# A change to a kernel

A Trainium2 kernel in Tile for eight cores. Each change is traced through the code before it is run; then its result is given, and at the end why.

## The inputs

From the reference program:

~~~python
kernel_name = 'mk_seq_postln_d1_jaxref_r4_87d275'
~~~

The reference program's inputs, by name, type and shape, before any split over the cores:

~~~text
L0_attn_u: bfloat16 [2, 2048, 512]
L0_attn_W_in: bfloat16 [2184, 512]
L0_attn_conv_w: bfloat16 [1152, 4]
L0_attn_conv_b: bfloat16 [1152]
L0_attn_dt_bias: bfloat16 [8]
L0_attn_A_log: bfloat16 [8]
L0_attn_D: bfloat16 [8]
L0_attn_norm_w: bfloat16 [1024]
L0_attn_W_out: bfloat16 [512, 1024]
L0_ffn_W_up: bfloat16 [2048, 512]
L0_ffn_W_gate: bfloat16 [2048, 512]
L0_ffn_W_down: bfloat16 [512, 2048]
~~~

## The kernel

This version passes the check below. Lines that stand in the diff are not repeated here, as marked.

~~~python
import numpy as np
import ml_dtypes
import concourse.bass as bass
import concourse.tile as tile
from concourse import mybir
from concourse.kernels.custom_comms.mesh import tile_mesh_allgather_device
BF = mybir.dt.bfloat16
F32 = mybir.dt.float32
ACT = mybir.ActivationFunctionType
ALU = mybir.AluOpType
GROUPS = [list(range(8))]
ALL8 = ("core_a", "core_b", "hbm")
def input_shard_spec():
    return {
        "L0_attn_u": ("core_a", None, None),
        "L0_attn_W_out": (None, ALL8),
        "L0_attn_norm_w": (ALL8,),
        "L0_ffn_W_up": (ALL8, None),
        "L0_ffn_W_gate": (ALL8, None),
        "L0_ffn_W_down": (None, ALL8),
    }
def _tables():
    i = np.arange(128)
    ident = np.eye(128)
    tri_gt = (i[:, None] > i[None, :]) * 1.0
    tri_le = (i[:, None] <= i[None, :]) * 1.0
    ones = np.ones((128, 128))
    dup_b = ((i[:, None] < 64) & (i[:, None] == i[None, :] % 64)) * 1.0
    dup_c = ((i[:, None] >= 64) & (i[:, None] - 64 == i[None, :] % 64)) * 1.0
    cst = np.concatenate([ident, tri_gt, tri_le, ones, dup_b, dup_c], axis=1)
# ... lines 31 to 42 stand in the diff
    win = ins["L0_attn_W_in"]
# ... lines 44 to 55 stand in the diff
        cp = es.enter_context(tc.tile_pool(name="cp", bufs=1))
        wk = es.enter_context(tc.tile_pool(name="wk", bufs=2))
        pp = es.enter_context(tc.tile_pool(name="pp", bufs=6, space=bass.MemoryType.PSUM))
        ps = es.enter_context(tc.tile_pool(name="ps", bufs=2, space=bass.MemoryType.PSUM))
        def big(shape=(128, 512), dt=F32, name="pbig"):
            return pp.tile(list(shape), dt, tag="big", name=name)
        def small(shape, dt=F32, name="psml"):
            return ps.tile(list(shape), dt, tag="sml", name=name)
        def ct(shape, dt, name, tag=None):
# ... lines 65 to 96 stand in the diff
            for w in range(2):
                nc.gpsimd.dma_start(
                    out=cb_bc[half * 64:half * 64 + 64, w:w + 1],
                    in_=cbv[1024 + w * 64:1088 + w * 64][:, None],
# ... lines 101 to 162 stand in the diff
        mxd = ct([128, 4, 8], F32, "mxd")
        nc.vector.tensor_scalar(mxd[:], xdt[:], 0.0, None, op0=ALU.max)
# ... lines 165 to 183 stand in the diff
        nc.vector.tensor_copy(dec[64:128, :, :], ewp[64:128, 1, :, :, 1])
        pd = ct([128, 5, 4], F32, "pd")
# ... lines 186 to 265 stand in the diff
                for i in range(4):
                    for k in range(4):
                        nc.tensor.matmul(
                            pm[:, i * 128:(i + 1) * 128],
                            xT[:, hf * 4 + i, 1 + k + c * 128:129 + k + c * 128],
                            dg[:, hf * 4 + i, k, :],
                            start=False, stop=(k == 3 and i == 3),
                        )
# ... lines 274 to 286 stand in the diff
                nc.tensor.matmul(pS[o:o + 64, h // 2, :], Bw[:, c, h, :], xtok[:, c, h * 128:(h + 1) * 128], start=True, stop=True)
            dst = Tt[:, 0:512].rearrange("p (g q) -> p g q", g=4) if c == 3 else Pl[:, c + 1, :, :]
            if c == 0:
                nc.vector.tensor_copy(dst, pS[:])
# ... lines 291 to 354 stand in the diff
            nc.vector.bn_aggr(mv[:], st[:])
            rs = wk.tile([128, 1], F32, name="rs", tag="rs")
# ... lines 357 to 398 stand in the diff
~~~

## The check

Each version is built for the chip and then run in the instruction-level simulator with its race detector on. The run must end, and the outputs must be finite and agree with the reference within bounds. A version can fail by a data race, a semaphore race, a deadlock, NaN or inf, wrong values, a read of memory that it has not written, or a refusal by the build. The simulator fills memory that was never written with NaN and refuses most reads of bytes that still belong to an earlier tile. Tile gives a tile its slot at its first write; tiles of one tag take their slots in the order in which the code first writes them, while other ready work may be reordered; a deadlock over slots is found when the kernel is built.

## Change 1, to the kernel above

~~~diff
--- before.py
+++ after.py
@@ -31,12 +31,16 @@
     per = np.zeros((8, 128, 32), np.float32)
     for r in range(8):
         per[r, :, 0] = 1.0 if r % 4 else 0.0
-        for j in range(8):
-            m = 1.0 if (j // 4 == r // 4 and j < r) else 0.0
-            per[r, :, 1 + j] = m
-            per[r, :, 9 + j] = 1.0 - m
+        for j in range(3):
+            m = 1.0 if j < r % 4 else 0.0
+            per[r, :, 4 + 4 * j:8 + 4 * j] = m
+            per[r, :, 16 + 4 * j:20 + 4 * j] = 1.0 - m
     return cst.astype(ml_dtypes.bfloat16), per
+NWARM = 9
 def kernel(tc, ins, outs):
+    with tc.manual_schedule():
+        _kernel(tc, ins, outs)
+def _kernel(tc, ins, outs):
     nc = tc.nc
     out = outs[0]
     u_d = ins["L0_attn_u"]
@@ -44,12 +48,6 @@
     cst_np, per_np = _tables()
     cst_d = nc.inline_tensor(cst_np, name="cst_tab")
     per_d = nc.inline_tensor(per_np, name="per_tab")
-    pid_sp = nc.sync.partition_id()
-    q_sp = nc.sync.snap((pid_sp & 3) * 512)
-    h_sp = nc.sync.snap(((pid_sp + 3) & 3) * 512 + 496)
-    pid_g = nc.gpsimd.partition_id()
-    pid_a = nc.scalar.partition_id()
-    q_a = nc.scalar.snap((pid_a & 3) * 512)
     u2 = u_d.rearrange("b l d -> (b l) d")
     from contextlib import ExitStack
     with ExitStack() as es:
@@ -65,32 +63,41 @@
             return cp.tile(list(shape), dt, name=name, tag=tag or name)
         uT = ct([128, 4, 512], BF, "uT")
         uTh = ct([128, 4, 16], BF, "uTh")
-        wTd = ct([128, 4, 16], BF, "wTd")
-        wTb = ct([128, 4, 128], BF, "wTb")
+        wTb = ct([128, 4, 144], BF, "wTb")
         wTx = ct([128, 4, 1024], BF, "wTx", "t_wTx")
         wTz = ct([128, 4, 1024], BF, "wTz", "t_wTz")
-        nc.sync.dma_start_transpose(uT[:], u2[bass.ds(q_sp, 512), :])
-        nc.sync.dma_start_transpose(wTd[:], win[2168:2184, :])
-        nc.sync.dma_start_transpose(wTb[:], win[2048:2176, :])
-        nc.sync.dma_start_transpose(uTh[:], u2[bass.ds(h_sp, 16), :])
+        pid_a = nc.scalar.partition_id()
+        q_a = nc.scalar.snap((pid_a & 3) * 512)
+        h_a = nc.scalar.snap(((pid_a + 3) & 3) * 512 + 496)
+        nc.sync.dma_start_transpose(wTb[:], win[2040:2184, :])
+        nc.scalar.dma_start_transpose(uT[:], u2[bass.ds(q_a, 512), :])
         for q in range(4):
             nc.sync.dma_start_transpose(wTx[:, :, q * 256:(q + 1) * 256], win[1024 + q * 256:1280 + q * 256, :])
+        nc.scalar.dma_start_transpose(uTh[:], u2[bass.ds(h_a, 16), :])
         for q in range(4):
             nc.sync.dma_start_transpose(wTz[:, :, q * 256:(q + 1) * 256], win[q * 256:256 + q * 256, :])
         cst = ct([128, 6, 128], BF, "cst")
-        nc.scalar.dma_start(out=cst[:], in_=cst_d[:, :].rearrange("p (a b) -> p a b", a=6))
+        nc.gpsimd.dma_start(out=cst[:], in_=cst_d[:, :].rearrange("p (a b) -> p a b", a=6))
         ident, tri_gt, tri_le, ones = cst[:, 0, :], cst[:, 1, :], cst[:, 2, :], cst[:, 3, :]
         dup_b, dup_c = cst[:, 4, :], cst[:, 5, :]
+        cw = ct([128, 9, 4], BF, "cw")
+        nc.gpsimd.dma_start(out=cw[:], in_=ins["L0_attn_conv_w"].rearrange("(a p) k -> p a k", p=128))
         rows = ct([128, 24], BF, "rows")
         nc.gpsimd.dma_start(out=rows[:, 0:8], in_=ins["L0_attn_dt_bias"][None, :].to_broadcast([128, 8]))
         nc.gpsimd.dma_start(out=rows[:, 8:16], in_=ins["L0_attn_A_log"][None, :].to_broadcast([128, 8]))
         nc.gpsimd.dma_start(out=rows[:, 16:24], in_=ins["L0_attn_D"][None, :].to_broadcast([128, 8]))
+        pid_g = nc.gpsimd.partition_id()
         per = ct([128, 32], F32, "per")
         nc.gpsimd.dma_start(out=per[:], in_=per_d[bass.ds(pid_g, 1), :, :].rearrange("o p f -> (o p) f"))
-        cw = ct([128, 9, 4], BF, "cw")
-        nc.scalar.dma_start(out=cw[:], in_=ins["L0_attn_conv_w"].rearrange("(a p) k -> p a k", p=128))
+        wun = ct([128, 2, 512], BF, "wun")
+        wgn = ct([128, 2, 512], BF, "wgn")
+        wdn = ct([128, 4, 256], BF, "wdn")
+        won = ct([128, 4, 128], BF, "won")
+        nc.scalar.dma_start(out=wun[:], in_=ins["L0_ffn_W_up"].rearrange("(a p) d -> p a d", p=128))
+        nc.scalar.dma_start(out=wgn[:], in_=ins["L0_ffn_W_gate"].rearrange("(a p) d -> p a d", p=128))
+        nc.scalar.dma_start(out=wdn[:], in_=ins["L0_ffn_W_down"].rearrange("(a p) d -> p a d", p=128))
         cb_row = ct([1, 1152], BF, "cb_row")
-        nc.scalar.dma_start(out=cb_row[:], in_=ins["L0_attn_conv_b"][None, :])
+        nc.gpsimd.dma_start(out=cb_row[:], in_=ins["L0_attn_conv_b"][None, :])
         cb_bc = ct([128, 2], BF, "cb_bc")
         cbv = ins["L0_attn_conv_b"]
         for half in range(2):
@@ -101,62 +108,53 @@
                 )
         nw = ct([128, 1], BF, "nw")
         nc.gpsimd.dma_start(out=nw[:], in_=ins["L0_attn_norm_w"][:, None])
-        wun = ct([128, 2, 512], BF, "wun")
-        wgn = ct([128, 2, 512], BF, "wgn")
-        wdn = ct([128, 4, 256], BF, "wdn")
-        won = ct([128, 4, 128], BF, "won")
-        nc.scalar.dma_start(out=wun[:], in_=ins["L0_ffn_W_up"].rearrange("(a p) d -> p a d", p=128))
-        nc.scalar.dma_start(out=wgn[:], in_=ins["L0_ffn_W_gate"].rearrange("(a p) d -> p a d", p=128))
-        nc.scalar.dma_start(out=wdn[:], in_=ins["L0_ffn_W_down"].rearrange("(a p) d -> p a d", p=128))
-        nc.scalar.dma_start(out=won[:], in_=ins["L0_attn_W_out"].rearrange("(a p) d -> p a d", p=128))
+        nc.gpsimd.dma_start(out=won[:], in_=ins["L0_attn_W_out"].rearrange("(a p) d -> p a d", p=128))
         un = ct([128, 4, 512], BF, "un")
-        nc.scalar.dma_start(out=un[:], in_=u2[bass.ds(q_a, 512), :].rearrange("(a p) d -> p a d", p=128))
+        wrm = ct([128, 512], BF, "wrm", "Gm")
+        nc.vector.memset(wrm[:], 0.0)
+        onesf = ct([128, 128], F32, "onesf")
+        nc.vector.memset(onesf[:], 1.0)
+        pwm = big(name="pwm")
+        for _ in range(NWARM):
+            nc.tensor.matmul(pwm[:], wrm[:, 0:128], wrm[:], start=True, stop=True)
+        pid_v = nc.vector.partition_id()
+        b_v = nc.vector.snap(pid_v & 4)
+        cwf = ct([128, 9, 4], F32, "cwf")
+        nc.vector.tensor_copy(cwf[:], cw[:])
+        tgf = ct([128, 128], F32, "tgf")
+        nc.vector.tensor_copy(tgf[:], tri_gt)
         rf = ct([128, 24], F32, "rf")
         nc.vector.tensor_copy(rf[:], rows[:])
         negA = ct([128, 8], F32, "negA")
         nc.scalar.activation(negA[:], rf[:, 8:16], ACT.Exp)
-        nc.vector.tensor_scalar(negA[:], negA[:], -1.0, None, op0=ALU.mult)
-        cwf = ct([128, 9, 4], F32, "cwf")
-        nc.vector.tensor_copy(cwf[:], cw[:])
-        cbf = ct([128, 2], F32, "cbf")
-        nc.vector.tensor_copy(cbf[:], cb_bc[:])
-        nwf = ct([128, 1], F32, "nwf")
-        nc.vector.tensor_copy(nwf[:], nw[:])
-        asum = ct([128, 3], F32, "asum")
-        junk = wk.tile([128, 1024], BF, name="junk", tag="junk")
-        for i, t in enumerate((wun, wgn, wdn)):
-            nc.scalar.activation(junk[:], t[:].rearrange("p a b -> p (a b)"), ACT.Abs, accum_out=asum[:, i:i + 1])
-        onesf = ct([128, 128], F32, "onesf")
-        nc.vector.memset(onesf[:], 1.0)
-        ps_s = small([1, 3], name="ps_s")
-        nc.tensor.matmul(ps_s[:], onesf[:, 0:1], asum[:], start=True, stop=True)
-        srow = ct([1, 8], F32, "srow")
-        nc.vector.memset(srow[:], 0.0)
-        nc.vector.tensor_copy(srow[:, 0:3], ps_s[:])
-        wug = ct([128, 2, 4, 256], BF, "wug")
-        wds = ct([128, 2, 512], BF, "wds")
-        wos = ct([128, 512], BF, "wos")
-        for w, t in enumerate((wun, wgn)):
-            pt = big([128, 4, 256], BF, "pt")
-            for k in range(4):
-                for a in range(2):
-                    nc.tensor.transpose(pt[:, k, a * 128:(a + 1) * 128], t[:, a, k * 128:(k + 1) * 128], ident)
-            nc.vector.tensor_copy(wug[:, w, :, :], pt[:])
-        pt = big([128, 2, 512], BF, "pt")
-        for a in range(2):
-            for k in range(4):
-                nc.tensor.transpose(pt[:, a, k * 128:(k + 1) * 128], wdn[:, k, a * 128:(a + 1) * 128], ident)
-        nc.vector.tensor_copy(wds[:], pt[:])
-        pt = big([128, 512], BF, "pt")
+        dg = ct([128, 8, 4, 128], BF, "dg")
+        dgb = ct([128, 4, 128], BF, "dgb")
+        dgc = ct([128, 4, 128], BF, "dgc")
         for k in range(4):
-            nc.tensor.transpose(pt[:, k * 128:(k + 1) * 128], won[:, k, :], ident)
-        nc.vector.tensor_scalar(wos[:], pt[:], nwf[:], None, op0=ALU.mult)
+            nc.vector.tensor_scalar(dgb[:, k, :], dup_b, cwf[:, 8, k:k + 1], None, op0=ALU.mult)
+            nc.vector.tensor_scalar(dgc[:, k, :], dup_c, cwf[:, 8, k:k + 1], None, op0=ALU.mult)
+        def pool_dg(i):
+            for k in range(4):
+                nc.gpsimd.tensor_scalar(dg[:, i, k, :], ident, cwf[:, i, k:k + 1], 1.0, op0=ALU.mult, op1=ALU.mult)
+        for i in range(5):
+            pool_dg(i)
         mhalf = ct([128, 4], F32, "mhalf")
         nc.gpsimd.memset(mhalf[:], -0.5)
+        xT = ct([128, 9, 516], BF, "xT", "t_xT")
         ps_dt = small([128, 4, 8], name="ps_dt")
         for c in range(4):
             for k in range(4):
-                nc.tensor.matmul(ps_dt[:, c, :], uT[:, k, c * 128:(c + 1) * 128], wTd[:, k, 8:16], start=k == 0, stop=k == 3)
+                nc.tensor.matmul(ps_dt[:, c, :], uT[:, k, c * 128:(c + 1) * 128], wTb[:, k, 136:144], start=k == 0, stop=k == 3)
+        ps_h = small([128, 9, 4], name="ps_h")
+        def inproj(i):
+            w, o = (wTb, 8) if i == 8 else (wTx, i * 128)
+            pm = big(name="pm")
+            for k in range(4):
+                nc.tensor.matmul(pm[:], w[:, k, o:o + 128], uT[:, k, :], start=k == 0, stop=k == 3)
+            for k in range(4):
+                nc.tensor.matmul(ps_h[:, i, :], w[:, k, o:o + 128], uTh[:, k, 12:16], start=k == 0, stop=k == 3)
+            return pm
+        pm8 = inproj(8)
         xdt = ct([128, 4, 8], F32, "xdt")
         nc.vector.tensor_tensor(xdt[:], ps_dt[:], rf[:, None, 0:8].to_broadcast([128, 4, 8]), ALU.add)
         axdt = ct([128, 4, 8], F32, "axdt")
@@ -165,19 +163,86 @@
         nc.vector.scalar_tensor_tensor(axdt[:], xdt[:], 0.0, mxd[:], op0=ALU.min, op1=ALU.subtract)
         nc.scalar.activation(axdt[:], axdt[:], ACT.Exp)
         nc.scalar.activation(axdt[:], axdt[:], ACT.Ln, bias=1.0)
+        nc.vector.tensor_copy(xT[:, 8, 4:516], pm8[:])
+        nc.vector.tensor_scalar(xT[:, 8, 0:4], ps_h[:, 8, :], per[:, 0:1], None, op0=ALU.mult)
+        pms = [inproj(0), inproj(1)]
         dt = ct([128, 4, 8], F32, "dt")
         nc.vector.tensor_tensor(dt[:], mxd[:], axdt[:], ALU.add)
         dA = ct([128, 4, 8], F32, "dA")
-        nc.vector.tensor_tensor(dA[:], dt[:], negA[:, None, :].to_broadcast([128, 4, 8]), ALU.mult)
-        tgf = ct([128, 128], F32, "tgf")
-        nc.vector.tensor_copy(tgf[:], tri_gt)
+        nc.vector.scalar_tensor_tensor(dA[:], dt[:], -1.0, negA[:, None, :].to_broadcast([128, 4, 8]), op0=ALU.mult, op1=ALU.mult)
+        rts = []
+        def build_rt(c):
+            rt = wk.tile([128, 8, 128], BF, name="rt", tag="rt")
+            for h in range(8):
+                nc.vector.tensor_scalar(rt[:, h, :], tri_le, dA[:, c, h:h + 1], None, op0=ALU.mult)
+            return rt
+        rt = build_rt(0)
         ps_w = small([128, 2, 32], name="ps_w")
         nc.tensor.matmul(ps_w[:, 0, :], tgf[:], dA[:].rearrange("p c h -> p (c h)"), start=True, stop=True)
         nc.tensor.matmul(ps_w[:, 1, :], onesf[:], dA[:].rearrange("p c h -> p (c h)"), start=True, stop=True)
         ew = ct([128, 2, 4, 8], F32, "ew")
         nc.scalar.activation(ew[:].rearrange("p a c h -> p (a c h)"), ps_w[:].rearrange("p a c -> p (a c)"), ACT.Exp)
+        for i in (0, 1):
+            nc.scalar.copy(xT[:, i, 4:516], pms[i][:])
+        asum = ct([128, 3], F32, "asum")
+        junk = wk.tile([128, 1024], BF, name="junk", tag="junk")
+        L = ct([128, 4, 8, 128], BF, "L", "t_L")
+        ec = ct([128, 4, 4, 128], BF, "ec")
+        for c in range(4):
+            pls = []
+            for g in range(2):
+                pl = big([128, 4, 128], name="pl")
+                nc.tensor.matmul(pl[:], tri_gt, rt[:, g * 4:(g + 1) * 4, :], start=True, stop=True)
+                pls.append(pl)
+            rtp = rt[:].rearrange("p (g e) s -> p g e s", e=2)
+            pe = big([128, 4, 128], name="pe")
+            nc.tensor.matmul(pe[0:64], ones[:, 0:64], rtp[:, :, 0, :], start=True, stop=True)
+            nc.tensor.matmul(pe[64:128], ones[:, 0:64], rtp[:, :, 1, :], start=True, stop=True)
+            if c < 3:
+                rt = build_rt(c + 1)
+                for i in (2 + 2 * c, 3 + 2 * c):
+                    pm = inproj(i)
+                    nc.vector.tensor_copy(xT[:, i, 4:516], pm[:])
+            for g in range(2):
+                nc.scalar.activation(L[:, c, g * 4:(g + 1) * 4, :], pls[g][:], ACT.Exp)
+            nc.scalar.activation(ec[:, c, :, :], pe[:], ACT.Exp)
+            if c < 3:
+                t = (wun, wgn, wdn)[c]
+                nc.scalar.activation(junk[:], t[:].rearrange("p a b -> p (a b)"), ACT.Abs, accum_out=asum[:, c:c + 1])
+        nc.vector.tensor_scalar(xT[:, 0:8, 0:4], ps_h[:, 0:8, :], per[:, 0:1], None, op0=ALU.mult)
         wv = ct([128, 4, 8], F32, "wv")
         nc.vector.tensor_tensor(wv[:], ew[:, 0, :, :], dt[:], ALU.mult)
+        gate = ct([128, 16], F32, "gate")
+        nc.vector.tensor_copy(gate[:, 0:4], wTx[:, 0, 0:1024:256])
+        nc.vector.tensor_copy(gate[:, 4:8], wTz[:, 0, 0:1024:256])
+        nc.vector.tensor_copy(gate[:, 8:9], uTh[:, 0, 0:1])
+        nc.vector.tensor_copy(gate[:, 9:10], uT[:, 0, 0:1])
+        nc.vector.tensor_copy(gate[:, 10:11], wTb[:, 0, 0:1])
+        sall = ct([8, 8], F32, "sall")
+        nc.vector.tensor_copy(sall[:], gate[0:8, 4:12])
+        srow = ct([1, 8], F32, "srow")
+        nc.vector.tensor_copy(srow[:], gate[0:1, 3:11])
+        ps_s = small([1, 3], name="ps_s")
+        nc.tensor.matmul(ps_s[:], onesf[:, 0:1], asum[:], start=True, stop=True)
+        nc.vector.tensor_copy(srow[:, 0:3], ps_s[:])
+        tile_mesh_allgather_device(tc, sall[:], srow[:], "R p f -> S (R p) f", replica_groups=GROUPS)
+        nc.scalar.dma_start(out=un[:], in_=u2[bass.ds(q_a, 512), :].rearrange("(a p) d -> p a d", p=128))
+        cbf = ct([128, 2], F32, "cbf")
+        nc.vector.tensor_copy(cbf[:], cb_bc[:])
+        BT = ct([128, 512], BF, "BT")
+        CT = ct([128, 512], BF, "CT")
+        for w, (dd, o) in enumerate(((dgb, BT), (dgc, CT))):
+            pm = big(name="pm")
+            for k in range(4):
+                nc.tensor.matmul(pm[:], dd[:, k, :], xT[:, 8, 1 + k:513 + k], start=k == 0, stop=k == 3)
+            nc.scalar.activation(o[:], pm[:], ACT.Silu, bias=cbf[:, w:w + 1])
+        Btok = ct([128, 4, 64], BF, "Btok")
+        pm = big([128, 4, 64], name="pm")
+        for c in range(4):
+            nc.tensor.matmul(pm[:, c, :], ones[0:1, :], cb_row[:, 1024:1088], start=True, stop=False)
+            for k in range(4):
+                nc.tensor.matmul(pm[:, c, :], xT[:, 8, 1 + k + c * 128:129 + k + c * 128], dgb[:, k, 0:64], start=False, stop=k == 3)
+        nc.scalar.activation(Btok[:], pm[:], ACT.Silu)
         dec = ct([128, 4, 4], F32, "dec")
         ewp = ew[:].rearrange("p a c (g e) -> p a c g e", e=2)
         nc.vector.tensor_copy(dec[0:64, :, :], ewp[0:64, 1, :, :, 0])
@@ -186,80 +251,17 @@
         nc.vector.memset(pd[:, 0, :], 1.0)
         for c in range(4):
             nc.vector.tensor_tensor(pd[:, c + 1, :], pd[:, c, :], dec[:, c, :], ALU.mult)
-        L = ct([128, 4, 8, 128], BF, "L")
-        ec = ct([128, 4, 4, 128], BF, "ec")
-        for c in range(4):
-            rt = wk.tile([128, 8, 128], BF, name="rt", tag="rt")
-            for h in range(8):
-                nc.vector.tensor_scalar(rt[:, h, :], tri_le, dA[:, c, h:h + 1], None, op0=ALU.mult)
-            for g in range(2):
-                pl = big([128, 4, 128], name="pl")
-                nc.tensor.matmul(pl[:], tri_gt, rt[:, g * 4:(g + 1) * 4, :], start=True, stop=True)
-                nc.scalar.activation(L[:, c, g * 4:(g + 1) * 4, :], pl[:], ACT.Exp)
-            rtp = rt[:].rearrange("p (g e) s -> p g e s", e=2)
-            pe = big([128, 4, 128], name="pe")
-            nc.tensor.matmul(pe[0:64], ones[:, 0:64], rtp[:, :, 0, :], start=True, stop=True)
-            nc.tensor.matmul(pe[64:128], ones[:, 0:64], rtp[:, :, 1, :], start=True, stop=True)
-            nc.scalar.activation(ec[:, c, :, :], pe[:], ACT.Exp)
-        sall = ct([8, 8], F32, "sall")
-        tile_mesh_allgather_device(tc, sall[:], srow[:], "R p f -> S (R p) f", replica_groups=GROUPS)
-        ps_sc = small([128, 3], name="ps_sc")
-        nc.tensor.matmul(ps_sc[:], onesf[0:8, :], sall[:, 0:3], start=True, stop=True)
-        sc = ct([128, 3], F32, "sc")
-        nc.vector.tensor_scalar(sc[:], ps_sc[:], 1.0 / (2048 * 512), 1e-8, op0=ALU.mult, op1=ALU.add)
-        isc = ct([128, 3], F32, "isc")
-        nc.vector.reciprocal(isc[:], sc[:])
-        sgd = ct([128, 1], F32, "sgd")
-        nc.vector.tensor_tensor(sgd[:], sc[:, 1:2], sc[:, 2:3], ALU.mult)
-        for i, v in enumerate((wug[:, 0, :, :].rearrange("p a b -> p (a b)"), wug[:, 1, :, :].rearrange("p a b -> p (a b)"), wds[:].rearrange("p a b -> p (a b)"))):
-            nc.vector.tensor_scalar(v, v, isc[:, i:i + 1], 192.0, op0=ALU.mult, op1=ALU.add)
-            nc.vector.tensor_scalar(v, v, 192.0, 1.0, op0=ALU.subtract, op1=ALU.min)
-            nc.vector.tensor_scalar(v, v, -1.0, None, op0=ALU.max)
-        wo_all = ct([128, 8, 512], BF, "wo_all")
-        tile_mesh_allgather_device(tc, wo_all[:], wos[:], "R p f -> S p R f", replica_groups=GROUPS)
-        wug_all = ct([128, 8, 2, 4, 256], BF, "wug_all", "big32")
-        tile_mesh_allgather_device(
-            tc, wug_all[:].rearrange("p r a b c -> p r (a b c)"), wug[:].rearrange("p a b c -> p (a b c)"), "R p f -> S p R f", replica_groups=GROUPS)
-        xT = ct([128, 9, 516], BF, "xT", "t_xT")
-        ps_h = small([128, 9, 4], name="ps_h")
-        for i in range(9):
-            w = wTb if i == 8 else wTx
-            o = 0 if i == 8 else i * 128
-            pm = big(name="pm")
-            for k in range(4):
-                nc.tensor.matmul(pm[:], w[:, k, o:o + 128], uT[:, k, :], start=k == 0, stop=k == 3)
-            for k in range(4):
-                nc.tensor.matmul(ps_h[:, i, :], w[:, k, o:o + 128], uTh[:, k, 12:16], start=k == 0, stop=k == 3)
-            if i % 2:
-                nc.scalar.copy(xT[:, i, 4:516], pm[:])
-            else:
-                nc.vector.tensor_copy(xT[:, i, 4:516], pm[:])
-        nc.vector.tensor_scalar(xT[:, :, 0:4], ps_h[:], per[:, 0:1], None, op0=ALU.mult)
-        dg = ct([128, 8, 4, 128], BF, "dg")
-        for i in range(8):
-            for k in range(4):
-                nc.gpsimd.tensor_scalar(dg[:, i, k, :], ident, cwf[:, i, k:k + 1], None, op0=ALU.mult)
-        dgb = ct([128, 4, 128], BF, "dgb")
-        dgc = ct([128, 4, 128], BF, "dgc")
-        for k in range(4):
-            nc.gpsimd.tensor_scalar(dgb[:, k, :], dup_b, cwf[:, 8, k:k + 1], None, op0=ALU.mult)
-            nc.gpsimd.tensor_scalar(dgc[:, k, :], dup_c, cwf[:, 8, k:k + 1], None, op0=ALU.mult)
-        BT = ct([128, 512], BF, "BT")
-        CT = ct([128, 512], BF, "CT")
-        for w, (dd, o) in enumerate(((dgb, BT), (dgc, CT))):
-            pm = big(name="pm")
-            for k in range(4):
-                nc.tensor.matmul(pm[:], dd[:, k, :], xT[:, 8, 1 + k:513 + k], start=k == 0, stop=k == 3)
-            nc.scalar.activation(o[:], pm[:], ACT.Silu, bias=cbf[:, w:w + 1])
-        Btok = ct([128, 4, 64], BF, "Btok")
-        pm = big([128, 4, 64], name="pm")
-        for c in range(4):
-            nc.tensor.matmul(pm[:, c, :], ones[0:1, :], cb_row[:, 1024:1088], start=True, stop=False)
-            for k in range(4):
-                nc.tensor.matmul(pm[:, c, :], xT[:, 8, 1 + k + c * 128:129 + k + c * 128], dgb[:, k, 0:64], start=False, stop=k == 3)
-        nc.scalar.activation(Btok[:], pm[:], ACT.Silu)
-        xtok = ct([128, 4, 1024], BF, "xtok")
-        for c in range(4):
+        Bw = ct([128, 4, 8, 64], BF, "Bw")
+        for c in range(4):
+            nc.vector.tensor_tensor(
+                Bw[:, c, :, :],
+                Btok[:, c, None, :].to_broadcast([128, 8, 64]),
+                wv[:, c, :, None].to_broadcast([128, 8, 64]),
+                ALU.mult)
+        for i in range(5, 8):
+            pool_dg(i)
+        xtok = ct([128, 4, 1024], BF, "xtok", "t_xtok")
+        def conv_x(c):
             for hf in range(2):
                 pm = big(name="pm")
                 nc.tensor.matmul(pm[:], ones[0:1, :], cb_row[:, hf * 512:(hf + 1) * 512], start=True, stop=False)
@@ -274,13 +276,8 @@
                 nc.scalar.activation(xtok[:, c, hf * 512:(hf + 1) * 512], pm[:], ACT.Silu)
         Pl = ct([128, 4, 4, 128], BF, "Pl")
         Tt = ct([128, 516], BF, "Tt")
-        Bw = ct([128, 4, 8, 64], BF, "Bw")
-        for c in range(4):
-            nc.vector.tensor_tensor(
-                Bw[:, c, :, :],
-                Btok[:, c, None, :].to_broadcast([128, 8, 64]),
-                wv[:, c, :, None].to_broadcast([128, 8, 64]),
-                ALU.mult)
+        nc.vector.tensor_copy(Tt[:, 512:516], pd[:, 4, :])
+        def state(c):
             pS = big([128, 4, 128], name="pS")
             for h in range(8):
                 o = (h % 2) * 64
@@ -291,64 +288,133 @@
             else:
                 for g in range(4):
                     nc.vector.scalar_tensor_tensor(dst[:, g, :], Pl[:, c, g, :], dec[:, c, g:g + 1], pS[:, g, :], op0=ALU.mult, op1=ALU.add)
-        nc.vector.tensor_copy(Tt[:, 512:516], pd[:, 4, :])
-        Tall = ct([128, 8, 516], BF, "Tall")
+        def make_M(c):
+            for h in range(8):
+                nc.vector.scalar_tensor_tensor(L[:, c, h, :], L[:, c, h, :], dt[:, c, h:h + 1], Gm[:, c, :], op0=ALU.mult, op1=ALU.mult)
+            nc.vector.tensor_tensor(ec[:, c, :, :], ec[:, c, :, :], CT[:, None, c * 128:(c + 1) * 128].to_broadcast([128, 4, 128]), ALU.mult)
+        conv_x(0)
+        pG = big([128, 4, 128], name="pG")
+        for c in range(4):
+            nc.tensor.matmul(pG[:, c, :], BT[0:64, c * 128:(c + 1) * 128], CT[0:64, c * 128:(c + 1) * 128], start=True, stop=True)
+        Gm = ct([128, 4, 128], BF, "Gm")
+        nc.vector.tensor_tensor(Gm[:], pG[:], tri_le[:, None, :].to_broadcast([128, 4, 128]), ALU.mult)
+        make_M(0)
+        wug = ct([128, 2, 4, 256], BF, "wug")
+        wds = ct([128, 2, 512], BF, "wds")
+        wos = ct([128, 512], BF, "wos")
+        ps_sc = small([128, 3], name="ps_sc")
+        nc.tensor.matmul(ps_sc[:], onesf[0:8, :], sall[:, 0:3], start=True, stop=True)
+        sc = ct([128, 3], F32, "sc")
+        nc.vector.tensor_scalar(sc[:], ps_sc[:], 1.0 / (2048 * 512), 1e-8, op0=ALU.mult, op1=ALU.add)
+        isc = ct([128, 3], F32, "isc")
+        nc.vector.reciprocal(isc[:], sc[:])
+        sgd = ct([128, 1], F32, "sgd")
+        nc.vector.tensor_tensor(sgd[:], sc[:, 1:2], sc[:, 2:3], ALU.mult)
+        c192 = ct([128, 1], F32, "c192")
+        nc.vector.memset(c192[:], 192.0)
+        nwf = ct([128, 1], F32, "nwf")
+        nc.vector.tensor_copy(nwf[:], nw[:])
+        pt = big([128, 512], BF, "pt")
+        for k in range(4):
+            nc.tensor.transpose(pt[:, k * 128:(k + 1) * 128], won[:, k, :], ident)
+        nc.vector.tensor_scalar(wos[:], pt[:], nwf[:], None, op0=ALU.mult)
+        wo_all = ct([128, 8, 512], BF, "wo_all")
+        tile_mesh_allgather_device(tc, wo_all[:], wos[:], "R p f -> S p R f", replica_groups=GROUPS)
+        def tern(v):
+            nc.vector.tensor_scalar(v, v, 193.0, 191.0, op0=ALU.min, op1=ALU.max)
+            nc.vector.tensor_scalar(v, v, 192.0, None, op0=ALU.subtract)
+        conv_x(1)
+        for w, t in enumerate((wun, wgn)):
+            pt = big([128, 4, 256], BF, "pt")
+            for k in range(4):
+                for a in range(2):
+                    nc.tensor.transpose(pt[:, k, a * 128:(a + 1) * 128], t[:, a, k * 128:(k + 1) * 128], ident)
+            nc.scalar.activation(wug[:, w, :, :], pt[:], ACT.Identity, bias=c192[:], scale=isc[:, w:w + 1])
+        for w in range(2):
+            tern(wug[:, w, :, :].rearrange("p a b -> p (a b)"))
+        wug_all = ct([128, 8, 2, 4, 256], BF, "wug_all")
+        tile_mesh_allgather_device(
+            tc, wug_all[:].rearrange("p r a b c -> p r (a b c)"), wug[:].rearrange("p a b c -> p (a b c)"), "R p f -> S p R f", replica_groups=GROUPS)
+        state(0)
+        conv_x(2)
+        state(1)
+        pt = big([128, 2, 512], BF, "pt")
+        for a in range(2):
+            for k in range(4):
+                nc.tensor.transpose(pt[:, a, k * 128:(k + 1) * 128], wdn[:, k, a * 128:(a + 1) * 128], ident)
+        nc.scalar.activation(wds[:], pt[:], ACT.Identity, bias=c192[:], scale=isc[:, 2:3])
+        make_M(1)
+        conv_x(3)
+        state(2)
+        tern(wds[:].rearrange("p a b -> p (a b)"))
+        zs = ct([128, 8, 512], BF, "zs", "t_zs")
+        def zproj(i):
+            pm = big(name="pm")
+            for k in range(4):
+                nc.tensor.matmul(pm[:], wTz[:, k, i * 128:(i + 1) * 128], uT[:, k, :], start=k == 0, stop=k == 3)
+            nc.scalar.activation(zs[:, i, :], pm[:], ACT.Silu)
+        zproj(0)
+        state(3)
+        Tall = ct([128, 8, 516], BF, "Tall", "t_Tall")
         tile_mesh_allgather_device(tc, Tall[:], Tt[:], "R p f -> S p R f", replica_groups=GROUPS)
         wd_all = ct([128, 8, 2, 512], BF, "wd_all")
         tile_mesh_allgather_device(
             tc, wd_all[:].rearrange("p r a b -> p r (a b)"), wds[:].rearrange("p a b -> p (a b)"), "R p f -> S p R f", replica_groups=GROUPS)
-        zs = ct([128, 8, 512], BF, "zs")
-        for i in range(8):
-            pm = big(name="pm")
-            for k in range(4):
-                nc.tensor.matmul(pm[:], wTz[:, k, i * 128:(i + 1) * 128], uT[:, k, :], start=k == 0, stop=k == 3)
-            nc.scalar.activation(zs[:, i, :], pm[:], ACT.Silu)
-        pG = big([128, 4, 128], name="pG")
-        for c in range(4):
-            nc.tensor.matmul(pG[:, c, :], BT[0:64, c * 128:(c + 1) * 128], CT[0:64, c * 128:(c + 1) * 128], start=True, stop=True)
-        Gm = ct([128, 4, 128], BF, "Gm")
-        nc.vector.tensor_tensor(Gm[:], pG[:], tri_le[:, None, :].to_broadcast([128, 4, 128]), ALU.mult)
-        for c in range(4):
-            for h in range(8):
-                nc.vector.scalar_tensor_tensor(L[:, c, h, :], L[:, c, h, :], dt[:, c, h:h + 1], Gm[:, c, :], op0=ALU.mult, op1=ALU.mult)
-            nc.vector.tensor_tensor(ec[:, c, :, :], ec[:, c, :, :], CT[:, None, c * 128:(c + 1) * 128].to_broadcast([128, 4, 128]), ALU.mult)
+        for i in range(1, 8):
+            zproj(i)
+        make_M(2)
+        make_M(3)
         DI = ct([128, 8, 128], BF, "DI")
         for h in range(8):
-            nc.gpsimd.tensor_scalar(DI[:, h, :], ident, rf[:, 16 + h:17 + h], None, op0=ALU.mult)
-        gk = ct([128, 8, 4], F32, "gk")
-        for j in range(7):
-            nc.vector.tensor_scalar(gk[:, j, :], Tall[:, j, 512:516], per[:, 1 + j:2 + j], per[:, 9 + j:10 + j], op0=ALU.mult, op1=ALU.add)
+            nc.vector.tensor_scalar(DI[:, h, :], ident, rf[:, 16 + h:17 + h], None, op0=ALU.mult)
+        Tv = Tall[:, bass.ds(b_v, 3), :]
+        gk = ct([128, 3, 4], F32, "gk")
+        mm = per[:, 4:16].rearrange("p (j g) -> p j g", j=3)
+        om = per[:, 16:28].rearrange("p (j g) -> p j g", j=3)
+        nc.vector.tensor_tensor(gk[:], Tv[:, :, 512:516], mm, ALU.mult)
+        nc.vector.tensor_tensor(gk[:], gk[:], om, ALU.add)
+        cf = ct([128, 3, 4], F32, "cf")
+        nc.vector.tensor_copy(cf[:, 2, :], mm[:, 2, :])
+        nc.vector.tensor_tensor(cf[:, 1, :], gk[:, 2, :], mm[:, 1, :], ALU.mult)
+        nc.vector.tensor_tensor(cf[:, 0, :], gk[:, 1, :], gk[:, 2, :], ALU.mult)
+        nc.vector.tensor_tensor(cf[:, 0, :], cf[:, 0, :], mm[:, 0, :], ALU.mult)
         Pin = ct([128, 4, 128], F32, "Pin")
-        nc.vector.memset(Pin[:], 0.0)
-        for j in range(7):
-            tmpT = wk.tile([128, 512], BF, name="tmpT", tag="tmpT")
-            nc.vector.tensor_scalar(tmpT[:], Tall[:, j, 0:512], per[:, 1 + j:2 + j], None, op0=ALU.mult)
+        for j in range(3):
             for g in range(4):
-                nc.vector.scalar_tensor_tensor(Pin[:, g, :], Pin[:, g, :], gk[:, j, g:g + 1], tmpT[:, g * 128:(g + 1) * 128], op0=ALU.mult, op1=ALU.add)
-        nc.vector.tensor_copy(Pl[:, 0, :, :], Pin[:])
+                src = Tall[:, bass.ds(b_v + j, 1), g * 128:(g + 1) * 128].rearrange("p o q -> p (o q)")
+                if j == 0:
+                    nc.vector.tensor_scalar(Pin[:, g, :], src, cf[:, j, g:g + 1], None, op0=ALU.mult)
+                else:
+                    dst = Pl[:, 0, g, :] if j == 2 else Pin[:, g, :]
+                    nc.vector.scalar_tensor_tensor(dst, src, cf[:, j, g:g + 1], Pin[:, g, :], op0=ALU.mult, op1=ALU.add)
         for c in range(1, 4):
             for g in range(4):
-                nc.vector.scalar_tensor_tensor(Pl[:, c, g, :], Pin[:, g, :], pd[:, c, g:g + 1], Pl[:, c, g, :], op0=ALU.mult, op1=ALU.add)
+                nc.vector.scalar_tensor_tensor(Pl[:, c, g, :], Pl[:, 0, g, :], pd[:, c, g:g + 1], Pl[:, c, g, :], op0=ALU.mult, op1=ALU.add)
         yg = ct([128, 8, 512], BF, "yg", "t_wTx")
         sq = ct([128, 8, 512], BF, "sq", "t_wTz")
         ps_v = small([128, 4], name="ps_v")
-        for h in range(8):
+        def y_diag(h):
             py = big(name="py")
-            o = (h % 2) * 64
             for c in range(4):
                 s = slice(c * 128, (c + 1) * 128)
                 nc.tensor.matmul(py[:, s], xtok[:, c, h * 128:(h + 1) * 128], L[:, c, h, :], start=True, stop=False)
                 nc.tensor.matmul(py[:, s], xtok[:, c, h * 128:(h + 1) * 128], DI[:, h, :], start=False, stop=False)
+            return py
+        def y_off(h, py):
+            o = (h % 2) * 64
+            for c in range(4):
+                s = slice(c * 128, (c + 1) * 128)
                 nc.tensor.matmul(py[:, s], Pl[o:o + 64, c, h // 2, :], ec[o:o + 64, c, h // 2, :], start=False, stop=True)
             nc.vector.tensor_tensor(yg[:, h, :], py[:], zs[:, h, :], ALU.mult)
-            nc.gpsimd.tensor_tensor(sq[:, h, :], yg[:, h, :], yg[:, h, :], ALU.mult)
-        for c in range(4):
-            for h in range(8):
-                nc.tensor.matmul(ps_v[:, c:c + 1], sq[:, h, c * 128:(c + 1) * 128], ones[:, 0:1], start=h == 0, stop=h == 7)
-        rr = ct([128, 4], F32, "rr")
-        nc.vector.tensor_scalar(rr[:], ps_v[:], 1.0 / 1024, 1e-5, op0=ALU.mult, op1=ALU.add)
-        nc.gpsimd.tensor_tensor(rr[:], rr[:], mhalf[:], ALU.pow)
-        def layernorm(dst, src, nm):
+            nc.scalar.activation(sq[:, h, :], yg[:, h, :], ACT.Square)
+        pys = [y_diag(h) for h in range(6)]
+        for h in range(2):
+            y_off(h, pys[h])
+        for h in range(6, 8):
+            pys.append(y_diag(h))
+        for h in range(2, 8):
+            y_off(h, pys[h])
+        def layernorm(dst, src):
             st = wk.tile([128, 6], F32, name="st", tag="st")
             mv = wk.tile([128, 2], F32, name="mv", tag="mv")
             nc.vector.bn_stats(st[:], src)
@@ -357,42 +423,61 @@
             nc.vector.tensor_scalar(rs[:], mv[:, 1:2], 1e-5, None, op0=ALU.add)
             nc.gpsimd.tensor_tensor(rs[:], rs[:], mhalf[:, 0:1], ALU.pow)
             nc.vector.tensor_scalar(dst, src, mv[:, 0:1], rs[:], op0=ALU.subtract, op1=ALU.mult)
-        x1 = ct([128, 4, 512], BF, "x1", "Pl")
+        x1 = ct([128, 4, 512], BF, "x1")
         x1T = ct([128, 4, 512], BF, "x1T", "ec")
+        rr = ct([128, 4], F32, "rr")
         for c in range(4):
             po = big(name="po")
             for h in range(8):
                 nc.tensor.matmul(po[:], yg[:, h, c * 128:(c + 1) * 128], wo_all[:, h, :], start=h == 0, stop=h == 7)
+            if c == 0:
+                for cc in range(4):
+                    for h in range(8):
+                        nc.tensor.matmul(ps_v[:, cc:cc + 1], sq[:, h, cc * 128:(cc + 1) * 128], ones[:, 0:1], start=h == 0, stop=h == 7)
+                nc.vector.tensor_scalar(rr[:], ps_v[:], 1.0 / 1024, 1e-5, op0=ALU.mult, op1=ALU.add)
+                nc.gpsimd.tensor_tensor(rr[:], rr[:], mhalf[:], ALU.pow)
             hh = wk.tile([128, 512], F32, name="hh", tag="hh")
             nc.vector.scalar_tensor_tensor(hh[:], po[:], rr[:, c:c + 1], un[:, c, :], op0=ALU.mult, op1=ALU.add)
-            layernorm(x1[:, c, :], hh[:], "a")
+            layernorm(x1[:, c, :], hh[:])
+        def x1_transpose(c):
             ptx = big([128, 4, 128], BF, "ptx")
             for k in range(4):
                 nc.tensor.transpose(ptx[:, k, :], x1[:, c, k * 128:(k + 1) * 128], ident)
             nc.scalar.copy(x1T[:, :, c * 128:(c + 1) * 128], ptx[:])
         hT = ct([128, 16, 512], BF, "hT", "t_xT")
-        for et in range(16):
+        def upgate(et, pu, pg, sl):
             r, a = et // 2, et % 2
-            pu = big(name="pu")
-            pg = big(name="pg")
-            for k in range(4):
-                nc.tensor.matmul(pu[:], wug_all[:, r, 0, k, a * 128:(a + 1) * 128], x1T[:, k, :], start=k == 0, stop=k == 3)
-            for k in range(4):
-                nc.tensor.matmul(pg[:], wug_all[:, r, 1, k, a * 128:(a + 1) * 128], x1T[:, k, :], start=k == 0, stop=k == 3)
+            for w, p in enumerate((pu, pg)):
+                for k in range(4):
+                    nc.tensor.matmul(p[:, sl], wug_all[:, r, w, k, a * 128:(a + 1) * 128], x1T[:, k, sl], start=k == 0, stop=k == 3)
+        def act(et, pu, pg):
             sl = wk.tile([128, 512], BF, name="sl", tag="sl")
             nc.scalar.activation(sl[:], pu[:], ACT.Silu, scale=sc[:, 0:1])
             nc.vector.tensor_tensor(hT[:, et, :], pg[:], sl[:], ALU.mult)
+        lo, hi = slice(0, 256), slice(256, 512)
+        x1_transpose(0)
+        x1_transpose(1)
+        pug = [(big(name="pu"), big(name="pg")) for _ in range(2)]
+        for et in range(2):
+            upgate(et, *pug[et], lo)
+        x1_transpose(2)
+        x1_transpose(3)
+        for et in range(2):
+            upgate(et, *pug[et], hi)
+            act(et, *pug[et])
+        for et in range(2, 16):
+            pu, pg = big(name="pu"), big(name="pg")
+            upgate(et, pu, pg, slice(0, 512))
+            act(et, pu, pg)
         fin = ct([128, 4, 512], BF, "fin", "Bw")
-        fin_all = ct([128, 8, 4, 512], BF, "fin_all", "big32")
-        ov = out.rearrange("b l d -> (b l) d").rearrange("(r t p) d -> p r t d", r=8, p=128)
+        ov = out.rearrange("b l d -> (b l) d").rearrange("(r t p) d -> p t r d", r=8, p=128)
         for c in range(4):
             pf = big(name="pf")
             for et in range(16):
                 nc.tensor.matmul(pf[:], hT[:, et, c * 128:(c + 1) * 128], wd_all[:, et // 2, et % 2, :], start=et == 0, stop=et == 15)
             hh = wk.tile([128, 512], F32, name="hh", tag="hh")
             nc.vector.scalar_tensor_tensor(hh[:], pf[:], sgd[:], x1[:, c, :], op0=ALU.mult, op1=ALU.add)
-            layernorm(fin[:, c, :], hh[:], "b")
-        tile_mesh_allgather_device(
-            tc, fin_all[:].rearrange("p r t d -> p r (t d)"), fin[:].rearrange("p t d -> p (t d)"), "R p f -> S p R f", replica_groups=GROUPS)
-        for r in range(8):
-            nc.sync.dma_start(out=ov[:, r, :, :], in_=fin_all[:, r, :, :])
+            layernorm(fin[:, c, :], hh[:])
+            fa = ct([128, 8, 512], BF, "fa%d" % c, ("t_L", "t_xtok", "t_zs", "t_Tall")[c])
+            tile_mesh_allgather_device(tc, fa[:], fin[:, c, :], "R p f -> S p R f", replica_groups=GROUPS)
+            nc.sync.dma_start(out=ov[:, c, :, :], in_=fa[:])
~~~

### Trace

1. Hunks in order.
- Tables: `per` columns 4..15 become masks and 16..27 their complements; `NWARM` and `manual_schedule` are new.
- Loads: `wTd` merges into `wTb` [128,4,144]; transposes are split over sync and scalar; plain loads move between queues.
- Setup: `wrm` (tag Gm), `pwm`, the `dgb`/`dgc`/`dg` builds, and `inproj` with `ps_h` (tag sml).
- Middle: rt/L/ec interleaved with `inproj`; `gate`, `sall`, `srow`, the first gather.
- Later: `conv_x`, `state`, `make_M`, the weight gathers, `zproj`, the Tall prefix through `b_v`, `y_diag`/`y_off`, `upgate` halves, and four output gathers through `fa` under tags t_L, t_xtok, t_zs, t_Tall.

2. Is the merged `wTb` indexed correctly? It loads `win[2040:2184, :]`, which is 144 rows, a multiple of 16. `o = 8` selects 2048..2175, and `136:144` selects 2176..2183. The old `wTd[:, k, 8:16]` was 2168+8 = 2176 onward. The rows agree.

3. Sync and scalar both issue transposes. The Trainium skill's DMA page warns that two transpose streams in flight together corrupt each other. Ordinary Tile tracking serializes these, and nothing here is inside a critical section. The printed lines show no lost edge.

4. Small PSUM slots (two): `ps_dt` takes slot 0 and `ps_h` slot 1. `ps_w` needs slot 0, released after the `xdt` add, which is issued earlier. `ps_s` follows the `ew` read of `ps_w`, and `ps_sc` follows the read of `ps_h[:, 0:8, :]`. No cycle.

5. Big slots (six), first trip: pwm 0, pm8 1, pms 2 and 3, pl 4 and 5, pe 0 (pwm has no reader), inproj(2) 1 after the copy of `pm8`, inproj(3) 2 after the scalar copy of `pms[0]`. That copy precedes the L exps on the scalar engine, so it does not wait behind them. Trip c=1 takes 3, then slots freed by the exps and DVE copies. Trip c=3 has no inproj. `rt` has two slots, and rt(2) waits only for matmuls on rt(0) issued earlier.

6. At the tail, six `y_diag` fill all six slots; `y_off(0)` and `y_off(1)` free two for heads 6 and 7. `pug` holds four slots, leaving two for `ptx`. No slot deadlock appears.

7. Space. The largest entries are wug_all 32768, t_xT 16384, wd_all 16384, Tall 8256, and eight of 8192 (wTx, wTz, dg, L, xtok, wo_all, zs, plus none hidden in `fa`). Correction: that list names seven of 8192, not eight. With the remaining tiles and 14528 for wk, the sum comes to about 203900 bytes against about 212,800, so roughly 9 KB remains.

8. Who writes `gate` before it is read? It is `ct([128, 16], F32, "gate")` with its own tag. The writes are:
- `gate[:, 0:4]` from wTx, `gate[:, 4:8]` from wTz
- `gate[:, 8:9]` from uTh, `gate[:, 9:10]` from uT, `gate[:, 10:11]` from wTb

Columns 0..10 are therefore written, and 11..15 are not. No memset of `gate` is printed, and the diff introduces the tile here in full.

9. The reads: `nc.vector.tensor_copy(srow[:], gate[0:1, 3:11])` takes 3..10, all written. `nc.vector.tensor_copy(sall[:], gate[0:8, 4:12])` takes 4..11. Column 11 on partitions 0..7 has no writer. The tag is used by no other printed tile, so those 32 bytes still hold the simulator's NaN fill. Could the later gather excuse it? It overwrites `sall`, and only `sall[:, 0:3]` feeds `ps_sc`, so the NaN would not reach the outputs. The copy itself still reads unwritten memory, on every schedule and every core.

10. `srow` is complete: columns 0..2 from `ps_s`, the rest from written gate columns. `asum` columns 0..2 are written at c = 0..2.

11. Prefix: `b_v` is 0 or 4, so `bass.ds(b_v, 3)` reaches at most index 6 of 8, and `b_v + j` at most 6. For mask m, gk = T*m + (1-m); coefficient 2 is m2, 1 is gk2*m1, 0 is gk1*gk2*m0. This equals the old recurrence over the three predecessors in the same batch. `Pl[:, 0]` is written at j=2 and then used with `pd`. Consistent.

12. Ternary rounding: `wug` is written as scale*x+192 in bf16, whose step near 192 is 1, then clamped to 191..193 and reduced by 192. This has the same meaning as before. The Identity activation reads PSUM, with scale and bias as [128,1] operands, which ScalarE allows.

13. Does splitting `y_diag` from `y_off` keep accumulation? The old loop ran start, DI and off for slice c before slice c+1 started. Now `y_diag` runs slices 0..3 in one bank, each with `start=True`, and only afterward does `y_off` add with `start=False`. The Trainium skill's PSUM page states that a first matmul clears the written bits of its whole 2 KiB bank on its quadrants. `py` is [128,512] F32, exactly one bank. Slice 3's start clears the bits of slices 0, 1 and 2. Slice 3 keeps its bits and accumulates. For c = 0, 1, 2, the `y_off` matmul finds clear bits and overwrites xtok·L and the DI term. On the chip, by that page, tokens 0..383 of each head lose their diagonal part: finite, wrong values.

14. Does `upgate` suffer likewise? The lo half finishes all its k before the hi half starts, and nothing adds to lo afterward. The hi start clears only bits. `ps_h` groups and the four `ps_v` columns also finish one at a time. Those hold.

15. Aliases: `wrm`/`Gm` are separated by the warm matmuls; `fa0` reuses L after the last `y_diag`, `fa1` xtok likewise, `fa2` zs after the yg products, and `fa3` Tall after the Pin chain. Tile orders each by release.

16. Weighing: two faults are certain. The PSUM clearing in step 13 would give wrong values on the chip. The read of `gate` column 11 in step 9 comes much earlier, before the first gather, and should stop the run on NaN-filled memory. If the simulator let a dead copy of NaN through, the fault of step 13 would remain. The forecast is a failure by the read of unwritten memory.

Verdict before the run: it reads memory that it has not written, or goes out of bounds (chance of passing: 4 in 100).

### Result

The version read memory that it had not written, or went out of bounds.

~~~text
concourse.bass_interp.WorkerFailure: Worker process crashed during simulation: 1 (exit code 1), 2 (exit code 1), 3 (exit code 1), 4 (exit code 1), 5 (exit code 1), 6 (exit code 1), 7 (exit code 1), 8 (exit code 1)
Worker 1 raised RuntimeError: Attempt to read data for sbuf tensor gate_426 (id: 49) accessed memory that's partially uninitialized
(The other workers' errors are in this exception's `raised`, and on stderr.)
~~~

## Trying a fix

Step 9 found this fault: the `gate` in the message is the source of the copy into `sall`, and its one unwritten column is 11. Reading `3:11`, as `srow` does, stays within the written columns and keeps the ordering. The patch also mends step 13's cleared bits.

~~~diff
--- before.py
+++ after.py
@@ -220,5 +220,5 @@
         nc.vector.tensor_copy(gate[:, 10:11], wTb[:, 0, 0:1])
         sall = ct([8, 8], F32, "sall")
-        nc.vector.tensor_copy(sall[:], gate[0:8, 4:12])
+        nc.vector.tensor_copy(sall[:], gate[0:8, 3:11])
         srow = ct([1, 8], F32, "srow")
         nc.vector.tensor_copy(srow[:], gate[0:1, 3:11])
@@ -398,5 +398,5 @@
             for c in range(4):
                 s = slice(c * 128, (c + 1) * 128)
-                nc.tensor.matmul(py[:, s], xtok[:, c, h * 128:(h + 1) * 128], L[:, c, h, :], start=True, stop=False)
+                nc.tensor.matmul(py[:, s], xtok[:, c, h * 128:(h + 1) * 128], L[:, c, h, :], start=c == 0, stop=False)
                 nc.tensor.matmul(py[:, s], xtok[:, c, h * 128:(h + 1) * 128], DI[:, h, :], start=False, stop=False)
             return py
~~~

Columns 3 to 10 of `gate` are all written, so `sall` gets eight defined columns. In `y_diag` only slice 0 clears the bank; slices 1 to 3 find clear bits, overwrite, and keep them set for DI and `y_off`. No tile, slot or byte is added. The risk is in what the early stop hid: races around the four output gathers, slot waits, or the runtime-indexed reads of `Tall`. A pass is likelier than not. Chance of passing: 73 in 100.

The patched version stopped with an error in the simulator.

~~~text
concourse.bass_interp.WorkerFailure: Worker process crashed during simulation: 2 (exit code 1), 3 (exit code 1), 4 (exit code 1), 5 (exit code 1), 6 (exit code 1), 8 (exit code 1)
Worker 2 raised RuntimeError: I-994: start=False matmul into py_939 outside an open accumulation group in that PSUM bank (none started, already stopped, or the data belongs to another group): missing start=True?
(The other workers' errors are in this exception's `raised`, and on stderr.)
~~~

### A second try, on top of the first

The read of `gate` is mended; the first patch fell short in the accumulation. The message names three possible states, and a count picks one. If tiles and instructions share one numbering, `py_939` is head 0's tile. Six `y_diag` calls of one tile and eight matmuls take 939 to 992, so I-993 is the c = 0 matmul of `y_off(0)` and I-994 its c = 1 matmul. The matmuls in `y_diag` had passed. The first patch made the four slices one group, opened at c = 0, but `y_off` still gives every slice `stop=True`: I-993 closes the group and I-994 adds outside it. The repair must stop only at the bank's last matmul, as `stop=(k == 3 and i == 3)` does in `conv_x`. Restoring a start per slice would bring step 13's overwriting back.

~~~diff
--- before.py
+++ after.py
@@ -405,5 +405,5 @@
             for c in range(4):
                 s = slice(c * 128, (c + 1) * 128)
-                nc.tensor.matmul(py[:, s], Pl[o:o + 64, c, h // 2, :], ec[o:o + 64, c, h // 2, :], start=False, stop=True)
+                nc.tensor.matmul(py[:, s], Pl[o:o + 64, c, h // 2, :], ec[o:o + 64, c, h // 2, :], start=False, stop=c == 3)
             nc.vector.tensor_tensor(yg[:, h, :], py[:], zs[:, h, :], ALU.mult)
             nc.scalar.activation(sq[:, h, :], yg[:, h, :], ACT.Square)
~~~

Each `py` bank now holds one group: 1 start, 12 matmuls over four slices, and 1 stop before the product with `zs`. The other printed groups either end before the next start in their bank or share a single start and stop. No tile or byte changes. What remains is the tail that no run has reached: the output projection, `upgate` halves and four gathers over reused tags, where a race or a value error could still show. Chance of passing: 83 in 100.

The patched version passed the check.

The run confirms that the accumulation in `py` is accepted with one start and one stop per bank, and that the values agree; the patched version was not run on a chip. The patch cures both faults and adds no order. It gives up nothing of the change: `y_diag` and `y_off` stay split. The shared start without the single stop is the version that the second run refused; no run tested per-slice starts with the late `y_off`.

## Why change 1 failed

The first rule comes from the check: the simulator refuses a `tensor_copy` that reads bytes that nothing wrote, even where the copied value is dead. Only the checker objects to this read, since only `sall[:, 0:3]` is used after the gather; the gather's inner lines are not printed. The kernel before the change had no `gate`.

The runs showed a second fault, in how `py` is accumulated. By the Trainium skill's PSUM page a start clears the written bits of the whole bank on the quadrants it writes, so it must not come while another slice there is still to be added to. The second run adds the simulator's rule for matmuls issued as these are: a stop closes the bank's group on the quadrants it writes, and an add there after it, without a new start, is refused. On the chip the same page gives a stop no observable effect, so there the shared start is what keeps the diagonal terms. Before the change each slice ran from its start to its stop before the next slice started, which protected the sums.

The trace in hindsight. Steps 8 and 9 decided the first result: they set the written columns against the read. The result settles the doubt left in step 16: the read itself is refused, although the copied value would never have reached an output.

Step 13 names the second fault, and its argument rests on the PSUM page's bank-wide clearing. No run tested its per-slice starts, because the first patch had already replaced them. It looked only at the starts and not at the per-slice stops in `y_off`; the second run showed that, once the slices share a group, the simulator refuses the add that follows the first stop.

Step 3 rests on Tile serializing transposes under `manual_schedule`, and step 15 on Tile's release ordering. The patched version keeps those lines unchanged, and its run bears out step 15 in the simulator. For step 3 the run shows only that nothing was reported; it does not show that the simulator would report two transpose streams in flight together.

To carry over. When a new scratch tile is filled column by column only to tie later copies to earlier loads, list the written columns and compare both ends of every slice read from it, even where the copied values are dead. When an accumulation is split so that several slices of one PSUM bank on the same quadrants stay open together, give them one start, at the first matmul of all; for the simulator, also give them one stop, at the last.
